# A change to a kernel

A Trainium2 kernel in Tile for eight cores. Each change is traced through the code before it is run; then its result is given, and at the end why.

## The inputs

From the reference program:

~~~python
kernel_name = 'mk_flamingo_gated_d1_seqx_r4_cf50c5'
~~~

The reference program's inputs, by name, type and shape, before any split over the cores:

~~~text
x: bfloat16 [8, 256, 512]
ctx_2048: bfloat16 [8, 256, 512]
g_xattn: bfloat16 [1]
g_ffn: bfloat16 [1]
L0_xattn_Wq: bfloat16 [512, 512]
L0_xattn_Wk: bfloat16 [128, 512]
L0_xattn_Wv: bfloat16 [128, 512]
L0_xattn_Wfc: bfloat16 [512, 512]
L0_xattn_bfc: bfloat16 [512]
L0_ffn_router_weight: bfloat16 [8, 512]
L0_ffn_sh_gate: bfloat16 [2048, 512]
L0_ffn_sh_up: bfloat16 [2048, 512]
L0_ffn_sh_down: bfloat16 [512, 2048]
L0_ffn_r_gate: bfloat16 [256, 512]
L0_ffn_r_up: bfloat16 [256, 512]
L0_ffn_r_down: bfloat16 [512, 256]
~~~

## The kernel

This version passes the check below.

~~~python
from concourse import mybir
from concourse.masks import make_identity
from concourse.replica_groups import get_cc_xor_peer_info
BF = mybir.dt.bfloat16
F32 = mybir.dt.float32
I32 = mybir.dt.int32
AF = mybir.ActivationFunctionType
OP = mybir.AluOpType
AX = mybir.AxisListType
ALL = ("core_a", "core_b", "hbm")
SHIFT = 0.14
PAD = 12
S_LO, S_HI = 1e-32, 1e34
def input_shard_spec():
    return {
        "x": (ALL, None, None),
        "ctx_2048": (ALL, None, None),
        "L0_xattn_Wfc": (ALL, None),
        "L0_ffn_sh_gate": (ALL, None),
        "L0_ffn_sh_up": (ALL, None),
        "L0_ffn_sh_down": (None, ALL),
        "L0_ffn_r_gate": (ALL, None),
        "L0_ffn_r_up": (ALL, None),
        "L0_ffn_r_down": (ALL, None),
    }
def kernel(tc, ins, outs):
    nc = tc.nc
    out = outs[0]
    from contextlib import ExitStack
    PE, ACT, DVE, POOL = mybir.EngineType.PE, mybir.EngineType.Activation, mybir.EngineType.DVE, mybir.EngineType.Pool
    with ExitStack() as ctx:
        cst = ctx.enter_context(tc.sbuf_pool(name="cst", bufs=1))
        wk = ctx.enter_context(tc.sbuf_pool(name="wk", bufs=2))
        ps = ctx.enter_context(tc.psum_pool(name="ps", bufs=1))
        def T(shape, dt, name):
            return cst.tile(shape, dt, name=name)
        def bank(tag, shape, dt=F32, bufs=1):
            return ps.tile(list(shape), dt, name=tag, tag=tag, bufs=bufs)
        SC = lambda shape=(128, 2, 512), dt=F32: bank("sc", shape, dt, bufs=2)
        GU = lambda shape=(128, 512), dt=F32: bank("gu", shape, dt, bufs=2)
        M = lambda shape=(128, 512), dt=F32: bank("m", shape, dt)
        DN = lambda shape=(128, 512), dt=F32: bank("dn", shape, dt)
        cs = lambda c: slice(c * 128, (c + 1) * 128)
        ctx.enter_context(tc.manual_schedule(engines={PE, ACT, DVE, POOL}))
        x_sb = T([128, 2, 512], BF, "x_sb")
        ctx_sb = T([128, 2, 512], BF, "ctx_sb")
        wk_sb = T([128, 512], BF, "wk_sb")
        wv_sb = T([128, 512], BF, "wv_sb")
        wq_sb = T([128, 4, 512], BF, "wq_sb")
        fc_sb = T([64, 512], BF, "fc_sb")
        g_sb = T([128, 2, 512], BF, "g_sb")
        u_sb = T([128, 2, 512], BF, "u_sb")
        d_sb = T([128, 4, 256], BF, "d_sb")
        rg_sb = T([32, 512], BF, "rg_sb")
        ru_sb = T([32, 512], BF, "ru_sb")
        rd_sb = T([64, 256], BF, "rd_sb")
        rt_sb = T([8, 512], BF, "rt_sb")
        bfc_sb = T([128, 512], BF, "bfc_sb")
        gx_sb = T([128, 2], BF, "gx_sb")
        xv = ins["x"][0].rearrange("(t p) d -> p t d", p=128)
        wqv = ins["L0_xattn_Wq"].rearrange("(b p) d -> p b d", p=128)
        gv = ins["L0_ffn_sh_gate"].rearrange("(b p) d -> p b d", p=128)
        uv = ins["L0_ffn_sh_up"].rearrange("(b p) d -> p b d", p=128)
        sp, aq = nc.sync.dma_start, nc.scalar.dma_start
        sp(out=x_sb[:, 0], in_=xv[:, 0])
        aq(out=wq_sb[:, 0:2], in_=wqv[:, 0:2])
        sp(out=wk_sb[:], in_=ins["L0_xattn_Wk"][:, :])
        aq(out=ctx_sb[:], in_=ins["ctx_2048"][0].rearrange("(t p) d -> p t d", p=128))
        sp(out=x_sb[:, 1], in_=xv[:, 1])
        sp(out=fc_sb[:], in_=ins["L0_xattn_Wfc"][:, :])
        sp(out=rg_sb[:], in_=ins["L0_ffn_r_gate"][:, :])
        sp(out=ru_sb[:], in_=ins["L0_ffn_r_up"][:, :])
        sp(out=g_sb[:, 0], in_=gv[:, 0])
        sp(out=u_sb[:, 0], in_=uv[:, 0])
        sp(out=wq_sb[:, 2:4], in_=wqv[:, 2:4])
        sp(out=wv_sb[:], in_=ins["L0_xattn_Wv"][:, :])
        sp(out=gx_sb[:, 0:1], in_=ins["g_xattn"][:].partition_broadcast(128))
        sp(out=gx_sb[:, 1:2], in_=ins["g_ffn"][:].partition_broadcast(128))
        sp(out=g_sb[:, 1], in_=gv[:, 1])
        sp(out=u_sb[:, 1], in_=uv[:, 1])
        sp(out=d_sb[:], in_=ins["L0_ffn_sh_down"].rearrange("(b p) d -> p b d", p=128))
        sp(out=rd_sb[:], in_=ins["L0_ffn_r_down"][:, :])
        sp(out=rt_sb[:], in_=ins["L0_ffn_router_weight"][:, :])
        sp(out=bfc_sb[:], in_=ins["L0_xattn_bfc"][:].partition_broadcast(128))
        wz = T([128, 512], BF, "wz")
        nc.vector.memset(wz[:].bitcast(F32), 0.0)
        mhalf = T([128, 1], F32, "mhalf")
        nc.vector.memset(mhalf[:], -0.5)
        warm = T([128, 1], F32, "warm")
        nc.scalar.activation(warm[:], mhalf[:], AF.Exp)
        ones = T([128, 128], BF, "ones")
        nc.gpsimd.memset(ones[:], 1.0)
        ident = T([128, 128], BF, "ident")
        make_identity(nc, ident[:])
        va = T([128, 2, 8, 17], BF, "va")
        nc.gpsimd.memset(va[:], 1.0)
        par = T([128, 2], F32, "par")
        for r in range(2):
            nc.vector.tensor_reduce(par[:, r:r + 1], ident[:].rearrange("p (j e) -> p j e", e=32)[:, :, 16 * r:16 * r + 16], axis=AX.XY, op=OP.add)
        wqT = T([128, 4, 4, 128], BF, "wqT")
        wkT = T([128, 4, 128], BF, "wkT")
        wvT = T([128, 4, 128], BF, "wvT")
        V, A, G = nc.vector.tensor_copy, nc.scalar.copy, nc.gpsimd.tensor_copy
        def ln_stats(src, tagp):
            st = wk.tile([128, 6], F32, name=tagp + "st")
            nc.vector.bn_stats(st[:], src)
            return ln_rest(st, tagp)
        def ln_rest(st, tagp):
            mv = wk.tile([128, 2], F32, name=tagp + "mv")
            nc.vector.bn_aggr(mv[:], st[:])
            ve = wk.tile([128, 1], F32, name=tagp + "ve")
            nc.vector.tensor_scalar(ve[:], mv[:, 1:2], 1e-5, None, op0=OP.add)
            rs = wk.tile([128, 1], F32, name=tagp + "rs")
            nc.gpsimd.tensor_tensor(rs[:], ve[:], mhalf[:], op=OP.pow)
            return mv, rs
        def ln_apply(dst, src, mv, rs):
            nc.vector.tensor_scalar(dst, src, mv[:, 0:1], rs[:], op0=OP.subtract, op1=OP.mult)
        ctxT = T([128, 4, 256], BF, "ctxT")
        xn = T([128, 2, 512], BF, "xn")
        xnT = T([128, 2, 4, 128], BF, "xnT")
        kT = T([128, 2, 256], BF, "kT")
        qT = T([128, 2, 512], BF, "qT")
        def wq_T(b, pt):
            for c in range(4):
                nc.tensor.transpose(pt[:, c, :], wq_sb[:, b, cs(c)], ident[:])
        def wq_cp(b, pt, cp):
            cp(wqT[:, :, :, 32 * b:32 * b + 32].rearrange("p c h (g d) -> p c g h d", d=16),
               pt[:].rearrange("p c (g h d) -> p c g h d", g=2, d=16))
        def T4(pt, src, cols=4):
            for c in range(cols):
                nc.tensor.transpose(pt[:, c, :], src[:, cs(c)], ident[:])
        LO, HI, FULL = slice(0, 64), slice(64, 128), slice(0, 128)
        def q_mm(t, rr, pq, hhs=range(4)):
            for hh in hhs:
                for c in range(4):
                    nc.tensor.matmul(pq[rr, cs(hh % (pq.shape[1] // 128))], wqT[:, c, hh, rr], xnT[:, t, c, :], start=(c == 0), stop=(c == 3))
        def q_cp(t, rr, pq, cp, c=slice(0, 512)):
            cp(qT[rr, t, c], pq[rr, c] if pq.shape[1] == 512 else pq[rr, :])
        def k_mm(pk, kt):
            for c in range(4):
                nc.tensor.matmul(pk[:, cs(kt)], wkT[:, c, :], ctxT[:, c, cs(kt)], start=(c == 0), stop=(c == 3))
        def k_cp(pk, r, kt):
            nc.vector.tensor_scalar(kT[:, r, cs(kt)], pk[:, cs(kt)], par[:, r:r + 1], None, op0=OP.mult)
        def heat(tile_, n):
            for _ in range(n):
                nc.tensor.matmul(tile_, ones[:], wz[:, 0:tile_.shape[-1]], start=True, stop=True)
        P = [T([128, 2, 2, 2, 4, 128], BF, f"P{s}") for s in range(2)]
        at = [T([128, 512], BF, f"at{t}") for t in range(2)]
        aT = [T([128, 4, 128], BF, f"aT{t}") for t in range(2)]
        den = T([128, 4, 16], F32, "den")
        def p2_tile(t, s, k, mT=None):
            kt, r2 = k // 2, k % 2
            sc = SC()
            for i in range(2):
                r = slice(64 * s + 32 * i, 64 * s + 32 * i + 32)
                nc.tensor.matmul(sc[:, i, :], kT[r, r2, cs(kt)], qT[r, t, :], start=True, stop=(mT is None))
                if mT is not None:
                    nc.tensor.matmul(sc[:, i, :], mT[0][r, r2, :], mT[1][r], start=False, stop=True)
            nc.scalar.activation(P[s][:, kt, r2].rearrange("p i h q -> p (i h q)"), sc[:].rearrange("p i n -> p (i n)"), AF.Exp,
                                 scale=0.25, bias=cb[:] if mT is None else 0.0)
        def av(t, s, pool=None):
            po = (pool or M)([128, 16, 17])
            for j in range(4):
                for hh in range(4):
                    for kt in range(2):
                        nc.tensor.matmul(po[:, 4 * j + hh, :], P[s][:, kt, j % 2, j // 2, hh, :], va[:, kt, 4 * s + j, :],
                                         start=(kt == 0), stop=(kt == 1))
            rc = den[:, 2 * t + s, :].rearrange("p (h o) -> p h o", o=1)
            nc.vector.reciprocal(rc, po[:, :, 16:17])
            nc.vector.tensor_tensor(at[t][:, s * 256:(s + 1) * 256].rearrange("p (h d) -> p h d", d=16),
                                    po[:, :, 0:16], rc.broadcast_to([128, 16, 16]), op=OP.mult)
        def at_T(t, s, pool, cp):
            pa = pool([128, 2, 128], BF)
            T4(pa, at[t][:, s * 256:(s + 1) * 256], 2)
            cp(aT[t][:, 2 * s:2 * s + 2, :], pa[:])
        pA = T([128, 512], BF, "pA")
        pB = T([128, 1024], BF, "pB")
        pC = T([128, 1024], BF, "pC")
        pD = T([128, 1152], BF, "pD")
        aA = T([128, 8, 512], BF, "aA")
        aB = T([128, 8, 1024], BF, "aB")
        aC = T([128, 8, 1024], BF, "aC")
        aD = T([128, 8, 1152], BF, "aD")
        rtT = T([128, 4, 8], BF, "rtT")
        def tr(groups, cps, pool=None):
            pt = (pool or GU)([128, sum(n * len(srcs) for _, srcs, n in groups)], BF)
            o = 0
            for _, srcs, n in groups:
                for sap in srcs:
                    nc.tensor.transpose(pt[:, o:o + n], sap, ident[0:n, 0:n])
                    o += n
            o = 0
            for (dst, srcs, n), cp in zip(groups, cps):
                if cp is not None:
                    cp(dst, pt[:, o:o + n * len(srcs)])
                o += n * len(srcs)
        def send(a, p):
            with tc.collective(replica_groups=[list(range(8))], shared_outs=[a[:]], sems=1) as cc:
                inc = cc.remote_dma_broadcast_einops(a[:], p[:], remote_sem=cc.sems[0], repeat="R p f -> S p R f")
                cc.wait_inc(cc.sems[0], inc, acquire=[a[:]])
        C4 = lambda t_: [t_[:, cs(c)] for c in range(4)]
        cv = lambda a, o, c, n: a[:, :, o:o + c * n].rearrange("p r (c n) -> p r c n", c=c)
        fcw = cv(aA, 0, 4, 64)
        rgw, ruw = cv(aA, 256, 4, 32), cv(aA, 384, 4, 32)
        gw = [cv(aB, 0, 4, 128), cv(aC, 0, 4, 128)]
        uw = [cv(aB, 512, 4, 128), cv(aC, 512, 4, 128)]
        dw = aD[:, :, 0:1024]
        rdw = cv(aD, 1024, 2, 64)
        rgp = T([128, 2, 4, 128], BF, "rgp")
        rup = T([128, 2, 4, 128], BF, "rup")
        x1 = T([128, 2, 512], F32, "x1")
        xn2T = T([128, 2, 4, 128], BF, "xn2T")
        tg = T([128, 2], F32, "tg")
        tgh = T([128, 1], F32, "tgh")
        bt = T([128, 512], F32, "bt")
        xb = T([128, 2, 512], F32, "xb")
        def fc_mm(t, s, pf):
            for c in (2 * s, 2 * s + 1):
                nc.tensor.matmul(pf[:], aT[t][:, c, :], fcw[:, :, c, :], start=(c == 0), stop=(c == 3))
        def chain1(t, pf):
            nc.vector.scalar_tensor_tensor(x1[:, t, :], pf[:].rearrange("p r n -> p (r n)"), tg[:, 0:1], xb[:, t, :], op0=OP.mult, op1=OP.add)
            return ln_stats(x1[:, t, :], "l2")
        def chain2(t, ln):
            xn2 = wk.tile([128, 512], BF, name="xn2")
            ln_apply(xn2[:], x1[:, t, :], *ln)
            return xn2
        def chain3(t, xn2, pool, cp=V):
            pa = pool([128, 4, 128], BF)
            T4(pa, xn2)
            cp(xn2T[:, t], pa[:])
        ys = [T([128, 8, 512], BF, f"ys{t}") for t in range(2)]
        CUTS = [(0, 256), (256, 384), (384, 512)]
        yh = [T([128, 8, 256], BF, f"yh{i}") for i in range(2)]
        hs = [[T([128, 2, 128], BF, f"h{t}{k}") for k in range(9)] for t in range(2)]
        cw = [T([128, 1], F32, f"cw{t}") for t in range(2)]
        rhs = lambda t, c: xn2T[:, t, c, :]
        def router(t):
            pl = M([128, 8])
            for c in range(4):
                nc.tensor.matmul(pl[:], rhs(t, c), rtT[:, c, :], start=(c == 0), stop=(c == 3))
            top = wk.tile([128, 8], F32, name="top")
            nc.vector.max(top[:], pl[:])
            nt = wk.tile([128, 1], F32, name="nt")
            nc.vector.tensor_scalar(nt[:], top[:, 0:1], -1.0, None, op0=OP.mult)
            e2 = wk.tile([128, 2], F32, name="e2")
            sm = wk.tile([128, 1], F32, name="sm")
            nc.scalar.activation(e2[:], top[:, 0:2], AF.Exp, bias=nt[:], accum_out=sm[:])
            def rest():
                rs = wk.tile([128, 1], F32, name="rsm")
                nc.vector.reciprocal(rs[:], sm[:])
                w2 = wk.tile([128, 2], F32, name="w2")
                nc.vector.tensor_scalar(w2[:], e2[:], rs[:], None, op0=OP.mult)
                nc.vector.tensor_reduce(cw[t][:], w2[:], axis=AX.X, op=OP.add)
                nc.vector.tensor_tensor(cw[t][:], cw[t][:], tgh[:], op=OP.mult)
            return rest
        def gu(t, k, pg):
            if k == 0:
                ws = [lambda c, w=w, q=q: w[:, q, c, :] for w in (rgp, rup) for q in range(2)]
            else:
                b, rp = (k - 1) // 4, (k - 1) % 4
                ws = [lambda c, w=w[b], r=2 * rp + i: w[:, r, c, :] for w in (gw, uw) for i in range(2)]
            for n, w in enumerate(ws):
                for c in range(4):
                    nc.tensor.matmul(pg[:, n, :], w(c), rhs(t, c), start=(c == 0), stop=(c == 3))
            th = wk.tile([128, 2, 128], F32, name="th", bufs=3)
            nc.scalar.activation(th[:], pg[:, 0:2, :], AF.Tanh, scale=0.5)
            return th, pg
        def gu2(t, k, st):
            th, pg = st
            a = wk.tile([128, 2, 128], F32, name="sa", bufs=3)
            nc.vector.scalar_tensor_tensor(a[:], th[:], 1.0, pg[:, 0:2, :], op0=OP.add, op1=OP.mult)
            nc.vector.tensor_tensor(hs[t][k][:], a[:], pg[:, 2:4, :], op=OP.mult)
        x1r = [T([128, 512], F32, f"x1r{t}") for t in range(2)]
        def dn_r(t, pd):
            for q in range(2):
                nc.tensor.matmul(pd[:], hs[t][0][:, q, :], rdw[:, :, q, :], start=(q == 0), stop=(q == 1))
            nc.vector.scalar_tensor_tensor(x1r[t][:], pd[:].rearrange("p r n -> p (r n)"), cw[t][:], x1[:, t, :], op0=OP.mult, op1=OP.add)
        def dn_s(t, k, pd):
            b, rp = (k - 1) // 4, (k - 1) % 4
            for i in range(2):
                nc.tensor.matmul(pd[:], hs[t][k][:, i, :], dw[:, 2 * rp + i, b * 512:(b + 1) * 512],
                                 start=(k == 1 and i == 0), stop=(k == 8 and i == 1))
        def dn_h(k, cut, pd):
            b, rp = (k - 1) // 4, (k - 1) % 4
            for i in range(2):
                nc.tensor.matmul(pd[:], hs[1][k][:, i, :], dw[:, 2 * rp + i, b * 512 + cut[0]:b * 512 + cut[1]],
                                 start=(k == 1 and i == 0), stop=(k == 8 and i == 1))
        def y_h(i, pd):
            b, e = CUTS[i]
            y = T([128, e - b], BF, f"yo{i}")
            nc.vector.scalar_tensor_tensor(y[:], pd[:], tgh[:], x1r[1][:, b:e], op0=OP.mult, op1=OP.add)
            return y
        def end_h(ysrc):
            n = len(CUTS)
            with tc.collective(replica_groups=[list(range(8))], shared_outs=[y[:] for y in yh], sems=n) as cc:
                for arm in tc.SwitchCoreId([POOL], n=128):
                    rank = arm.logical % 8
                    peer = get_cc_xor_peer_info(arm.logical, rank, node_id_4=arm.node_id_4)
                    for i, (b, e) in enumerate(CUTS):
                        o = b % 256
                        cc.remote_dma(yh[b // 256][:, rank, o:o + e - b], ysrc[i][:], remote_sem=cc.sems[i], pid=peer.peer_pid,
                                      routing_id=peer.peer_routing_id, dma_engine_mask=peer.peer_dma_mask)
                    if rank == 0:
                        inc = sum(bin(get_cc_xor_peer_info(arm.logical + r, r, node_id_4=arm.node_id_4).peer_dma_mask).count("1")
                                  for r in range(8))
                        for i, (b, e) in enumerate(CUTS):
                            cc.wait_inc(cc.sems[i], inc, acquire=[yh[b // 256][:]])
            for i in range(2):
                nc.sync.dma_start(out=out[:, 128:256, i * 256:(i + 1) * 256].rearrange("r p d -> p r d"), in_=yh[i][:])
        def end(t, pd):
            y = T([128, 512], BF, f"y{t}")
            nc.vector.scalar_tensor_tensor(y[:], pd[:], tgh[:], x1r[t][:], op0=OP.mult, op1=OP.add)
            send(ys[t], y)
            nc.sync.dma_start(out=out[:, t * 128:(t + 1) * 128, :].rearrange("r p d -> p r d"), in_=ys[t][:])
        G4 = (128, 4, 128)
        B4 = ([128, 4, 128], BF)
        hot = DN()
        heat(hot[:], 7)
        ln0 = ln_stats(x_sb[:, 0, :], "l1")
        q0, q1 = GU(*B4), GU(*B4)
        wq_T(0, q0)
        wq_T(1, q1)
        wq_cp(1, q1, A)
        ln_apply(xn[:, 0, :], x_sb[:, 0, :], *ln0)
        wq_cp(0, q0, V)
        px = M(*B4)
        T4(px, xn[:, 0, :])
        V(xnT[:, 0], px[:])
        pc = SC(*B4)
        T4(pc, ctx_sb[:, 0])
        A(ctxT[:, :, cs(0)], pc[:])
        pw = DN(*B4)
        T4(pw, wk_sb)
        V(wkT[:], pw[:])
        pc = SC(*B4)
        T4(pc, ctx_sb[:, 1])
        pqa, pqb = GU((128, 256)), M((128, 256))
        q_mm(0, LO, pqa, (0, 1))
        qm, km = T([128, 1], BF, "qm"), T([128, 1], BF, "km")
        nc.vector.tensor_reduce(qm[LO, :], pqa[LO, :], axis=AX.X, op=OP.max, apply_absolute_value=True)
        q_cp(0, LO, pqa, A, slice(0, 256))
        pk = DN((128, 256))
        k_mm(pk, 0)
        nc.vector.tensor_reduce(km[LO, :], pk[LO, 0:128], axis=AX.X, op=OP.max, apply_absolute_value=True)
        k_cp(pk, 0, 0)
        q_mm(0, LO, pqb, (2, 3))
        q_cp(0, LO, pqb, A, slice(256, 512))
        A(ctxT[:, :, cs(1)], pc[:])
        pcb = SC((128, 1))
        nc.tensor.matmul(pcb[:], qm[LO, :].broadcast_to([64, 128]), km[LO, :], start=True, stop=True)
        cb = T([128, 1], F32, "cb")
        nc.vector.tensor_scalar(cb[:], pcb[:], -SHIFT / 16, None, op0=OP.mult)
        k_cp(pk, 1, 0)
        q2, q3 = GU(*B4), GU(*B4)
        wq_T(2, q2)
        wq_T(3, q3)
        p2_tile(0, 0, 0)
        wq_cp(2, q2, V)
        wq_cp(3, q3, V)
        st1 = wk.tile([128, 6], F32, name="l1st")
        nc.vector.bn_stats(st1[:], x_sb[:, 1, :])
        nc.scalar.activation(tg[:], gx_sb[:], AF.Tanh)
        k_mm(pk, 1)
        p2_tile(0, 0, 1)
        k_cp(pk, 0, 1)
        k_cp(pk, 1, 1)
        ln1 = ln_rest(st1, "l1")
        pq = GU()
        q_mm(0, HI, pq, (0, 1))
        p2_tile(0, 0, 2)
        q_mm(0, HI, pq, (2, 3))
        q_cp(0, HI, pq, V)
        ln_apply(xn[:, 1, :], x_sb[:, 1, :], *ln1)
        p2_tile(0, 0, 3)
        ptA = M((128, 512), BF)
        tr([(pA[:, 0:256], C4(fc_sb), 64), (pA[:, 256:512], C4(rg_sb) + C4(ru_sb), 32)], [None, None], lambda *a: ptA)
        V(pA[:], ptA[:])
        send(aA, pA)
        nc.gpsimd.tensor_scalar(tgh[:], tg[:, 1:2], 0.5, None, op0=OP.mult)
        nc.gpsimd.tensor_scalar(bt[:], bfc_sb[:], tg[:, 0:1], None, op0=OP.mult)
        nc.gpsimd.tensor_tensor(xb[:, 0, :], x_sb[:, 0, :], bt[:], op=OP.add)
        p2_tile(0, 1, 0)
        pt = GU(*B4)
        T4(pt, wv_sb)
        V(wvT[:], pt[:])
        p2_tile(0, 1, 1)
        px = DN(*B4)
        T4(px, xn[:, 1, :])
        V(xnT[:, 1], px[:])
        pv = GU([128, 2, 128])
        for kt in range(2):
            for c in range(4):
                nc.tensor.matmul(pv[:, kt, :], ctxT[:, c, cs(kt)], wvT[:, c, :], start=(c == 0), stop=(c == 3))
        V(va[:, :, :, 0:16], pv[:].rearrange("p k (g d) -> p k g d", d=16))
        p2_tile(0, 1, 2)
        ptb = M([128, 1024], BF)
        tr([(pB[:], C4(g_sb[:, 0]) + C4(u_sb[:, 0]), 128)], [None], lambda *a: ptb)
        V(pB[:], ptb[:])
        send(aB, pB)
        p2_tile(0, 1, 3)
        av(0, 0, DN)
        av(0, 1, GU)
        for q in range(2):
            nc.gpsimd.tensor_copy(rgp[:, q].rearrange("p c (r n) -> p r c n", r=4), rgw[:, 4 * q:4 * q + 4])
            nc.gpsimd.tensor_copy(rup[:, q].rearrange("p c (r n) -> p r c n", r=4), ruw[:, 4 * q:4 * q + 4])
        pq = GU()
        at_T(0, 0, M, V)
        q_mm(1, FULL, pq)
        q_cp(1, FULL, pq, A)
        pf0 = DN((128, 8, 64))
        fc_mm(0, 0, pf0)
        at_T(0, 1, GU, V)
        p2_tile(1, 0, 0)
        fc_mm(0, 1, pf0)
        p2_tile(1, 0, 1)
        p2_tile(1, 0, 2)
        ln = chain1(0, pf0)
        ptc = M([128, 1024], BF)
        tr([(pC[:], C4(g_sb[:, 1]) + C4(u_sb[:, 1]), 128)], [A], lambda *a: ptc)
        send(aC, pC)
        nc.gpsimd.tensor_tensor(xb[:, 1, :], x_sb[:, 1, :], bt[:], op=OP.add)
        for y in yh:
            nc.gpsimd.memset(y[:].bitcast(F32), 0.0)
        p2_tile(1, 0, 3)
        xn2 = chain2(0, ln)
        ptd = GU([128, 1024], BF)
        tr([(pD[:, 0:1024], [d_sb[:, o, cs(b)] for b in range(2) for o in range(4)], 128)], [None], lambda *a: ptd)
        p2_tile(1, 1, 0)
        hot = DN()
        heat(hot[:], 1)
        chain3(0, xn2, DN)
        pte = M([128, 160], BF)
        tr([(pD[:, 1024:1152], [rd_sb[:, cs(c)] for c in range(2)], 64), (rtT[:].rearrange("p c n -> p (c n)"), C4(rt_sb), 8)], [None, None], lambda *a: pte)
        p2_tile(1, 1, 1)
        V(pD[:, 0:1024], ptd[:])
        V(pD[:, 1024:1152], pte[:, 0:128])
        V(rtT[:].rearrange("p c n -> p (c n)"), pte[:, 128:160])
        send(aD, pD)
        s0 = gu(0, 1, GU(G4))
        p2_tile(1, 1, 2)
        p2_tile(1, 1, 3)
        av(1, 0)
        s1 = gu(0, 2, GU(G4))
        gu2(0, 1, s0)
        av(1, 1)
        gu2(0, 2, s1)
        at_T(1, 0, SC, A)
        s0 = gu(0, 3, GU(G4))
        gu2(0, 3, s0)
        pf1 = DN((128, 8, 64))
        at_T(1, 1, M, A)
        fc_mm(1, 0, pf1)
        fc_mm(1, 1, pf1)
        s1 = gu(0, 4, GU(G4))
        ln = chain1(1, pf1)
        s0 = gu(0, 0, SC(G4))
        mm = T([128, 2], F32, "mm")
        nc.vector.tensor_reduce(mm[:, 0:1], den[:], axis=AX.XY, op=OP.max)
        nc.vector.tensor_reduce(mm[:, 1:2], den[:], axis=AX.XY, op=OP.min)
        b0 = T([128, 1], F32, "b0")
        nc.vector.tensor_scalar(b0[:], mm[:, 0:1], 1.0 / S_LO, None, op0=OP.is_gt)
        bad = T([128, 1], BF, "bad")
        nc.vector.scalar_tensor_tensor(bad[:], mm[:, 1:2], 1.0 / S_HI, b0[:], op0=OP.is_lt, op1=OP.add)
        gu2(0, 4, s1)
        s1 = gu(0, 5, SC(G4))
        pb = M([1, 1])
        nc.tensor.matmul(pb[:], bad[:], ones[:, 0:1], start=True, stop=True)
        gu2(0, 0, s0)
        flag = T([1, 1], I32, "flag")
        V(flag[:], pb[:])
        xn2 = chain2(1, ln)
        s0 = gu(0, 6, GU(G4))
        gu2(0, 5, s1)
        s1 = gu(0, 7, SC(G4))
        chain3(1, xn2, M, A)
        gu2(0, 6, s0)
        fv = nc.values_load(flag[0:1, 0:1], min_val=0, max_val=256)
        s0 = gu(0, 8, GU(G4))
        rest0 = router(0)
        gu2(0, 7, s1)
        s1 = gu(1, 1, SC(G4))
        rest0()
        gu2(0, 8, s0)
        s0 = gu(1, 2, GU(G4))
        gu2(1, 1, s1)
        dn_r(0, SC((128, 8, 64)))
        gu2(1, 2, s0)
        pd0 = DN()
        for k in range(1, 9):
            dn_s(0, k, pd0)
        with tc.If(fv > 0):
            Mp = T([128, 4, 128], BF, "Mp")
            nc.vector.memset(Mp[:].bitcast(F32), 0.0)
            mTs = T([128, 4, 128], BF, "mTs")
            on = T([128, 2, 128], BF, "on")
            for r2 in range(2):
                sel = wk.tile([128, 1], F32, name="sel")
                nc.vector.tensor_reduce(sel[:], ident[:].rearrange("p (j e) -> p j e", e=32)[:, :, 2 * r2:2 * r2 + 2], axis=AX.XY, op=OP.add)
                nc.vector.tensor_scalar(on[:, r2, :], ones[:], sel[:], None, op0=OP.mult)
            for t in range(2):
                for s in range(2):
                    for i in range(2):
                        for r2 in range(2):
                            r = slice(64 * s + 32 * i, 64 * s + 32 * i + 32)
                            o = 64 * s + 32 * i + 2 * r2
                            sc = SC((128, 4, 256))
                            for hh in range(4):
                                nc.tensor.matmul(sc[:, hh, :], qT[r, t, cs(hh)], kT[r, r2, :], start=True, stop=True)
                            mx = wk.tile([128, 4], F32, name="mx")
                            nc.vector.tensor_reduce(mx[:], sc[:], axis=AX.X, op=OP.max, negate=True)
                            V(Mp[:, :, o], mx[:])
                            nc.vector.tensor_tensor(Mp[:, :, o + 1], mx[:], Mp[:, :, o], op=OP.subtract)
                    pm = M([128, 4, 128], BF)
                    for hh in range(4):
                        nc.tensor.transpose(pm[:, hh, :], Mp[:, hh, :], ident[:])
                    V(mTs[:], pm[:])
                    for k in range(4):
                        p2_tile(t, s, k, (on, mTs))
                    av(t, s)
                    at_T(t, s, GU, V)
                pf = GU((128, 8, 64))
                fc_mm(t, 0, pf)
                fc_mm(t, 1, pf)
                chain3(t, chain2(t, chain1(t, pf)), M)
            router(0)()
            for k in range(9):
                gu2(0, k, gu(0, k, GU(G4)))
            dn_r(0, GU((128, 8, 64)))
            for k in range(1, 9):
                dn_s(0, k, pd0)
            for k in (1, 2):
                gu2(1, k, gu(1, k, GU(G4)))
            heat(GU()[:], PAD)
        rest1 = router(1)
        s0 = gu(1, 3, SC(G4))
        end(0, pd0)
        rest1()
        s1 = gu(1, 0, GU(G4))
        gu2(1, 3, s0)
        s0 = gu(1, 4, SC(G4))
        gu2(1, 0, s1)
        s1 = gu(1, 5, GU(G4))
        gu2(1, 4, s0)
        s0 = gu(1, 6, SC(G4))
        gu2(1, 5, s1)
        s1 = gu(1, 7, GU(G4))
        gu2(1, 6, s0)
        dn_r(1, M((128, 8, 64)))
        s0 = gu(1, 8, SC(G4))
        gu2(1, 7, s1)
        ysrc = []
        for i, (cut, pool) in enumerate(zip(CUTS, (DN, M, GU, GU))):
            pd = pool((128, cut[1] - cut[0]))
            for k in range(1, 9):
                if i == 0 and k == 8:
                    gu2(1, 8, s0)
                dn_h(k, cut, pd)
            ysrc.append(y_h(i, pd))
        end_h(ysrc)
~~~

## The check

Each version is built for the chip and then run in the instruction-level simulator with its race detector on. The run must end, and the outputs must be finite and agree with the reference within bounds. A version can fail by a data race, a semaphore race, a deadlock, NaN or inf, wrong values, a read of memory that it has not written, or a refusal by the build. The simulator fills memory that was never written with NaN and refuses most reads of bytes that still belong to an earlier tile. Tile gives a tile its slot at its first write; tiles of one tag take their slots in the order in which the code first writes them, while other ready work may be reordered; a deadlock over slots is found when the kernel is built. The race detector takes semaphore waits and drains, with what follows from them, as order. Queue order serves between TensorE's matmuls and transposes, except in the row-tile case below; on another engine it does not order a compute instruction's write after an earlier compute instruction's read, whatever the distance. It also counts as data races, when nothing orders them, two engines on one PSUM bank and 32-partition quadrant, reads included; two matmuls from different row tiles of one tiling mode into one bank and quadrant; and two Pool instructions in which different Q7 cores both read or both write the same 16 partitions, the cores being counted from each operand's start partition. A wait on an engine's compute instruction covers its earlier compute instructions. Most reads of SBUF or PSUM bytes last written under another tensor's name are refused, padding included.

## Change 1, to the kernel above

~~~diff
--- before.py
+++ after.py
@@ -160,7 +160,7 @@
                                  scale=0.25, bias=cb[:] if mT is None else 0.0)
         def av(t, s, pool=None):
             po = (pool or M)([128, 16, 17])
-            for j in range(4):
+            for j in (0, 2, 1, 3):
                 for hh in range(4):
                     for kt in range(2):
                         nc.tensor.matmul(po[:, 4 * j + hh, :], P[s][:, kt, j % 2, j // 2, hh, :], va[:, kt, 4 * s + j, :],
@@ -353,93 +353,92 @@
         k_cp(pk, 1, 0)
         q2, q3 = GU(*B4), GU(*B4)
         wq_T(2, q2)
+        nc.scalar.activation(tg[:], gx_sb[:], AF.Tanh)
+        p2_tile(0, 0, 0)
         wq_T(3, q3)
-        p2_tile(0, 0, 0)
         wq_cp(2, q2, V)
+        ptA = M((128, 512), BF)
+        tr([(pA[:, 0:256], C4(fc_sb), 64), (pA[:, 256:512], C4(rg_sb) + C4(ru_sb), 32)], [None, None], lambda *a: ptA)
+        p2_tile(0, 0, 1)
         wq_cp(3, q3, V)
-        st1 = wk.tile([128, 6], F32, name="l1st")
-        nc.vector.bn_stats(st1[:], x_sb[:, 1, :])
-        nc.scalar.activation(tg[:], gx_sb[:], AF.Tanh)
+        V(pA[:], ptA[:])
+        send(aA, pA)
         k_mm(pk, 1)
-        p2_tile(0, 0, 1)
         k_cp(pk, 0, 1)
         k_cp(pk, 1, 1)
-        ln1 = ln_rest(st1, "l1")
         pq = GU()
         q_mm(0, HI, pq, (0, 1))
         p2_tile(0, 0, 2)
         q_mm(0, HI, pq, (2, 3))
+        st1 = wk.tile([128, 6], F32, name="l1st")
+        nc.vector.bn_stats(st1[:], x_sb[:, 1, :])
         q_cp(0, HI, pq, V)
+        p2_tile(0, 0, 3)
+        ln1 = ln_rest(st1, "l1")
+        ptb = M([128, 1024], BF)
+        tr([(pB[:], C4(g_sb[:, 0]) + C4(u_sb[:, 0]), 128)], [None], lambda *a: ptb)
+        V(pB[:], ptb[:])
         ln_apply(xn[:, 1, :], x_sb[:, 1, :], *ln1)
-        p2_tile(0, 0, 3)
-        ptA = M((128, 512), BF)
-        tr([(pA[:, 0:256], C4(fc_sb), 64), (pA[:, 256:512], C4(rg_sb) + C4(ru_sb), 32)], [None, None], lambda *a: ptA)
-        V(pA[:], ptA[:])
-        send(aA, pA)
         nc.gpsimd.tensor_scalar(tgh[:], tg[:, 1:2], 0.5, None, op0=OP.mult)
         nc.gpsimd.tensor_scalar(bt[:], bfc_sb[:], tg[:, 0:1], None, op0=OP.mult)
+        send(aB, pB)
         nc.gpsimd.tensor_tensor(xb[:, 0, :], x_sb[:, 0, :], bt[:], op=OP.add)
         p2_tile(0, 1, 0)
         pt = GU(*B4)
         T4(pt, wv_sb)
         V(wvT[:], pt[:])
-        p2_tile(0, 1, 1)
         px = DN(*B4)
         T4(px, xn[:, 1, :])
         V(xnT[:, 1], px[:])
+        p2_tile(0, 1, 1)
         pv = GU([128, 2, 128])
         for kt in range(2):
             for c in range(4):
                 nc.tensor.matmul(pv[:, kt, :], ctxT[:, c, cs(kt)], wvT[:, c, :], start=(c == 0), stop=(c == 3))
         V(va[:, :, :, 0:16], pv[:].rearrange("p k (g d) -> p k g d", d=16))
         p2_tile(0, 1, 2)
-        ptb = M([128, 1024], BF)
-        tr([(pB[:], C4(g_sb[:, 0]) + C4(u_sb[:, 0]), 128)], [None], lambda *a: ptb)
-        V(pB[:], ptb[:])
-        send(aB, pB)
+        pq = GU()
+        q_mm(1, FULL, pq, (0, 1))
         p2_tile(0, 1, 3)
+        q_mm(1, FULL, pq, (2, 3))
+        q_cp(1, FULL, pq, V)
         av(0, 0, DN)
         av(0, 1, GU)
         for q in range(2):
             nc.gpsimd.tensor_copy(rgp[:, q].rearrange("p c (r n) -> p r c n", r=4), rgw[:, 4 * q:4 * q + 4])
             nc.gpsimd.tensor_copy(rup[:, q].rearrange("p c (r n) -> p r c n", r=4), ruw[:, 4 * q:4 * q + 4])
-        pq = GU()
+        p2_tile(1, 0, 0)
         at_T(0, 0, M, V)
-        q_mm(1, FULL, pq)
-        q_cp(1, FULL, pq, A)
         pf0 = DN((128, 8, 64))
+        p2_tile(1, 0, 1)
         fc_mm(0, 0, pf0)
         at_T(0, 1, GU, V)
-        p2_tile(1, 0, 0)
+        ptc = M([128, 1024], BF)
+        tr([(pC[:], C4(g_sb[:, 1]) + C4(u_sb[:, 1]), 128)], [V], lambda *a: ptc)
+        send(aC, pC)
         fc_mm(0, 1, pf0)
-        p2_tile(1, 0, 1)
+        ln = chain1(0, pf0)
         p2_tile(1, 0, 2)
-        ln = chain1(0, pf0)
-        ptc = M([128, 1024], BF)
-        tr([(pC[:], C4(g_sb[:, 1]) + C4(u_sb[:, 1]), 128)], [A], lambda *a: ptc)
-        send(aC, pC)
+        p2_tile(1, 0, 3)
         nc.gpsimd.tensor_tensor(xb[:, 1, :], x_sb[:, 1, :], bt[:], op=OP.add)
         for y in yh:
             nc.gpsimd.memset(y[:].bitcast(F32), 0.0)
-        p2_tile(1, 0, 3)
         xn2 = chain2(0, ln)
         ptd = GU([128, 1024], BF)
         tr([(pD[:, 0:1024], [d_sb[:, o, cs(b)] for b in range(2) for o in range(4)], 128)], [None], lambda *a: ptd)
-        p2_tile(1, 1, 0)
-        hot = DN()
-        heat(hot[:], 1)
-        chain3(0, xn2, DN)
         pte = M([128, 160], BF)
         tr([(pD[:, 1024:1152], [rd_sb[:, cs(c)] for c in range(2)], 64), (rtT[:].rearrange("p c n -> p (c n)"), C4(rt_sb), 8)], [None, None], lambda *a: pte)
-        p2_tile(1, 1, 1)
-        V(pD[:, 0:1024], ptd[:])
         V(pD[:, 1024:1152], pte[:, 0:128])
         V(rtT[:].rearrange("p c n -> p (c n)"), pte[:, 128:160])
+        p2_tile(1, 1, 0)
+        p2_tile(1, 1, 1)
+        av(1, 0)
+        chain3(0, xn2, DN)
+        V(pD[:, 0:1024], ptd[:])
         send(aD, pD)
         s0 = gu(0, 1, GU(G4))
         p2_tile(1, 1, 2)
         p2_tile(1, 1, 3)
-        av(1, 0)
         s1 = gu(0, 2, GU(G4))
         gu2(0, 1, s0)
         av(1, 1)
~~~

### Trace

1. Hunks in order.
   - `av`: group order `j` becomes 0,2,1,3. It touches `po` (M, DN or GU), `P[s]` and `va`.
   - Early part: the tanh into `tg` and `p2_tile(0,0,0)` move ahead of `wq_T(3, q3)`. `ptA`/`send(aA)` move up beside `p2_tile(0,0,1)`, and `ptb`/`send(aB)` to after `p2_tile(0,0,3)`. The `st1`/`ln1` work moves later.
   - Middle: `q_mm(1, FULL)` splits around `p2_tile(0,1,3)`, with its copy on DVE. `p2_tile(1,0,0)` and `(1,0,1)` move up. `ptc`/`send(aC)` precede `fc_mm(0,1)` and `chain1`, with the copy on DVE.
   - Late: the `hot` DN tile is gone, `pte` and its copies move up, and `av(1,0)` moves before `chain3(0)`.

2. Does the new `j` order break accumulation? `po` is 16·17·4 = 1088 B, inside one bank. Each (j,hh) runs kt=0 with start, then kt=1 with stop, before another group begins. The Trainium skill's PSUM page says a start clears the bank's bits but not its data, so finished columns keep their sums. Column `4*j+hh` and the `P` index use the same `j`. The layout is unchanged.

3. M has one slot. The order is px, pqb, ptA, ptb, at_T(0,0), ptc, pte, av(1,0), av(1,1). Releases: pqb by the ACT `q_cp(0, LO, pqb, A, ...)`, well before ptA. ptA is released by `V(pA[:], ptA[:])` and ptb by `V(pB[:], ptb[:])`. at_T(0,0) is freed by its DVE copy, ptc by V into pC, and pte by the two V copies now placed before `av(1,0)`. Had those copies stayed behind `av(1,0)`, DVE and PE would have locked; they precede it.

4. GU has two slots: pqa, q2, q3, pq, pt, pv, pq', av(0,1), at_T(0,1), ptd, gu(0,1), gu(0,2), gu(0,3). pq' needs pt freed by `V(wvT[:], pt[:])`, which comes earlier. av(0,1) needs pv freed by the `va` copy. at_T(0,1) needs pq' freed by `q_cp(1, FULL, pq, V)`, placed before `av(0, 0, DN)` on DVE. gu(0,1) needs at_T(0,1), and gu(0,2) needs ptd, whose `V(pD[:, 0:1024], ptd[:])` now sits after chain3 but before gu(0,2). No cycle.

5. DN: pk, px, av(0,0), pf0, chain3, pf1. pk ends at `k_cp(pk, 1, 1)` and pf0 at `chain1`. Dropping `hot` removes only a warm-up; nothing reads it. SC keeps two slots, each freed by an ACT exp issued in the same order.

6. Operands before first read. `p2_tile(0,0,1)` needs kT r2=1, kt=0, from `k_cp(pk, 1, 0)`, printed earlier. k=2,3 follow `k_cp(pk, 0, 1)` and `k_cp(pk, 1, 1)`. `q_mm(0, HI)` needs wqT columns 64–127, from both wq_cp 2 and 3, already issued. `q_mm(1, FULL)` reads `xnT[:, 1]`, written before `p2_tile(0,1,1)`. `p2_tile(1,0,0)` reads qT t=1, from the V copy just before `av(0,0)`. `tg` reads `gx_sb`, filled by its two DMAs.

7. Could `P[0]` be overwritten while av(0,0) reads it? `p2_tile(1,0,0)` stays after `av(0, 0, DN)` in the text, so the overwrite is tracked against those reads. `av(1,0)` follows `p2_tile(1,0,3)`, and `av(1,1)` follows `p2_tile(1,1,3)`. Both read complete data.

8. Pool order: send(aA), l1 pow, tgh, bt, send(aB), xb0, rgp/rup copies, send(aC), l2 pow, xb1, memsets, send(aD). Could a blocking receive close a ring? pA needs only early transposes. pB needs ptb, and its V follows `ln_rest`'s DVE part but not the pow result. pC needs ptc, which on PE stands behind `fc_mm(0,0)`, needing aA only. DVE reaches V(pC) before `chain1`. pD needs chain2 and so the l2 pow, issued after send(aC). Each wait points backwards, identically on all cores.

9. Collectives keep the order A, B, C, D, each with its own `sems=1`. The internals of `tc.collective` are not printed, and no count changes.

10. Row tiles: the K=32 score pairs still write separate banks `sc[:, 0]` and `sc[:, 1]`. The fc, rg and ru transposes all start at row 0. pf0's accumulation spans transposes and scores in other banks, so its start bits survive.

11. Engine legality: DVE replaces ACT in reading ptc and pq' from PSUM into bf16 SBUF, one PSUM input each, which is allowed.

12. No fault was found. The riskiest change is `av(1,0)` taking the single M slot straight after pte, closed by `V(rtT[:]...)` ahead of it. The forecast is a pass.

Verdict before the run: it passes the check (chance of passing: 86 in 100).

### Result

The version passed the check.

## Why change 1 passed

A near version deadlocked:

~~~text
concourse.bass_interp.DeadlockException: Deadlock detected!
Tile m_613 (needed by I-614, InstMatmult from kernel.py::166) is waiting for a slot of tag 'm' (without tag= or offset=, a tile's tag is its name) of pool 'ps' (bufs=1); all of that tag's slots are held by m_598.
If the tiles on a line above must be live at the same time, raise bufs= for their tag or give some of them another tag.
Core 0, ins I-615, InstMatmult from kernel.py::166 deadlocked waiting for instruction I-614, InstMatmult from kernel.py::166 to start in instruction I-615
[cut]
~~~

From that version to this one:

~~~diff
--- before.py
+++ after.py
@@ -429,4 +429,6 @@
         pte = M([128, 160], BF)
         tr([(pD[:, 1024:1152], [rd_sb[:, cs(c)] for c in range(2)], 64), (rtT[:].rearrange("p c n -> p (c n)"), C4(rt_sb), 8)], [None, None], lambda *a: pte)
+        V(pD[:, 1024:1152], pte[:, 0:128])
+        V(rtT[:].rearrange("p c n -> p (c n)"), pte[:, 128:160])
         p2_tile(1, 1, 0)
         p2_tile(1, 1, 1)
@@ -434,6 +436,4 @@
         chain3(0, xn2, DN)
         V(pD[:, 0:1024], ptd[:])
-        V(pD[:, 1024:1152], pte[:, 0:128])
-        V(rtT[:].rearrange("p c n -> p (c n)"), pte[:, 128:160])
         send(aD, pD)
         s0 = gu(0, 1, GU(G4))
~~~

The riskiest place is `av(1, 0)` moved ahead of `chain3(0, xn2, DN)`. Its `po` comes from `M`, tag `m`, which `bank` gives `bufs=1`. The previous `M` tile is `pte`, whose slot frees only once both its readers have run.

In the passing version `V(pD[:, 1024:1152], pte[:, 0:128])` and `V(rtT[:].rearrange(...), pte[:, 128:160])` come before `av(1, 0)`. DVE therefore frees the slot without needing anything from `po`.

The near version differs only in leaving those two lines after `V(pD[:, 0:1024], ptd[:])`. With DVE under `manual_schedule`, the copies then stood behind `nc.vector.reciprocal(rc, po[:, :, 16:17])`, which needs the `av` matmuls. Those matmuls needed the slot held by `pte`. The message shows this: `m_613`, needed by InstMatmult I-614, waits for a slot of `m` held by `m_598`. It does not name the variables, but line 166 is the matmul of `av`, counted from the header of change 1's first hunk. `av(1, 0)` is the first call of `av` to take an `m` tile, and the `m` tile before its `po` is `pte`.

The deciding rule, one slot per tag held until its readers finish, comes from `bufs=1` in the code and from the message. In the kernel before the change `av(1, 0)` came after `V(rtT...)`.

On a chip. No chip run of this version is shown, and a pass in the simulator leaves that open.

The trace in hindsight. Step 3 decided it: it named the single `m` slot, put `pte` just before `av(1,0)`, and predicted the lock that the near version then showed.

Step 5 is false in "each freed by an ACT exp": `pcb` is an SC tile read by the DVE `tensor_scalar` that writes `cb`.

Step 10 is false in "spans transposes and scores": between `fc_mm(0, 0, pf0)` and `fc_mm(0, 1, pf0)` only the transposes of `at_T(0, 1, GU, V)` and `ptc` remain, since `p2_tile(1, 0, 0)`, which stood between them before the change, and `p2_tile(1, 0, 1)` now both precede the first.

Neither touches the verdict. Step 9 left the unprinted internals of `tc.collective` open. Step 8's blocking receive is not at `cc.wait_inc` in `send`, which, called without `block_collective=True`, itself executes nothing and holds no engine; this core's later reads and writes of `a` wait for the count.

To carry over. When a block that takes a new tile from a single-slot tag moves earlier in a manual schedule, check that every reader of the previous tile of that tag comes before the new block's first dependent work on the reader's engine.
